# A change to a kernel

A Trainium2 kernel in raw Bass. Each change is traced through the code before it is run; then its result is given, and at the end why.

## The inputs

From the reference program:

~~~python
kernel_name = 'mk_flamingo_gated_d2_seqx_r8_68eb39'
~~~

The reference program's inputs, by name, type and shape:

~~~text
x: float32 [16, 256, 128]
ctx_1024: float32 [16, 1601, 128]
mask_BxS2_bf1: bool [16, 1601]
mask_Bx1xSxS2_ik1: int32 [16, 1, 256, 1601]
g_xattn: float32 [2]
g_ffn: float32 [2]
L0_xattn_Wq: float32 [128, 128]
L0_xattn_bq: float32 [128]
L0_xattn_Wk: float32 [128, 128]
L0_xattn_bk: float32 [128]
L0_xattn_Wv: float32 [128, 128]
L0_xattn_bv: float32 [128]
L0_xattn_Wo: float32 [128, 128]
L0_xattn_bo: float32 [128]
L0_ffn_W_fc: float32 [512, 128]
L0_ffn_ln_w: float32 [512]
L0_ffn_ln_b: float32 [512]
L0_ffn_W_proj: float32 [128, 512]
L1_xattn_Wq: float32 [128, 128]
L1_xattn_Wk: float32 [128, 128]
L1_xattn_Wv: float32 [128, 128]
L1_xattn_Wo: float32 [128, 128]
L1_xattn_bo: float32 [128]
L1_ffn_router_w: float32 [128, 8]
L1_ffn_w1: float32 [8, 128, 256]
L1_ffn_w3: float32 [8, 128, 256]
L1_ffn_w2: float32 [8, 256, 128]
~~~

## The kernel

This version passes the check below. Parts that the changes do not touch are left out, as marked.

~~~python
from contextlib import ExitStack
import concourse.bass as bass
from concourse import mybir
from concourse.alu_op_type import AluOpType as ALU
B, S, D = 16, 256, 128
S2 = 1601
H, DH = 16, 8
P = 128
QT = S // P
KT = -(-S2 // P)
S2P = KT * P
NT = B * QT
FF = 512
NE, FE = 8, 256
HP = H // 2
# ... lines 16 to 18 left out
ROWS_OF_HEADS = 2 * DH
MAX_ROW = NPROD * ROWS_OF_HEADS
BIAS_ROW = MAX_ROW + 6
SCALE = float(DH) ** -0.5
# ... lines 23 to 30 left out
ACT = mybir.ActivationFunctionType
AX = mybir.AxisListType
GROUPS = HP // 2
UNITS = GROUPS * KT * 2
HALF = UNITS // 2
KW = (401, 400, 400, 400)
KO = (0, 401, 801, 1201)
CHUNKS = HP * 2 * QT * 4
# ... lines 39 to 45 stand in the diff
def unit(u):
    g, r = divmod(u, 2 * KT)
    return g, r // 2, 2 * g + r % 2, r % 2
AT_EPI = (6, 9)
# ... lines 50 to 63 stand in the diff
        if x_in is not None:
            dve.wait_ge(x_in, 16)
        for t in range(NT):
            nc.vector.bn_stats(bn[:, t, :], x[:, QT + t, :])
        dve.drain()
        for t in range(NT):
            nc.vector.bn_aggr(mv[:, t, :], bn[:, t, :])
        dve.drain()
        nc.vector.tensor_scalar(ve[:], mv[:, :, 1], LN_EPS, None, ALU.add).then_inc(ve_ready, 1)
        dve.wait_ge(rstd_ready, 1)
    def on_gpsimd(pool):
# ... lines 75 to 77 left out
        nc.gpsimd.tensor_tensor(rstd[:], ve[:], minus_half[:], ALU.pow).then_inc(rstd_ready, 1)
    return on_vector, on_gpsimd
def attention(nc, layer, x, stats, ident, ident_bf, head_of, row_of, d, scratch):
    first = layer == 0
    with ExitStack() as ctx:
        def sb(name, shape, dt):
            return ctx.enter_context(nc.sbuf_tensor(f"a{layer}_{name}", shape, dt))
        def pb(name, shape, dt=F32):
            return ctx.enter_context(nc.psum_tensor(f"a{layer}_{name}", shape, dt))
        def sem(name):
            return ctx.enter_context(nc.semaphore(f"a{layer}_{name}"))
        bn, mv, ve, rstd, minus_half = stats
        kx = sb("kx", [P, 2, HP, S2P], BF16)
        qx = sb("qx", [P, 2, HP, 2, S], BF16)
        vx = sb("vx", [P, 2, KT, H, DH + 1], F32)
# ... lines 93 to 96 left out
        qf = sb("qf", [P, 2, S], F32)
        qr = sb("qr", [P, 2, S], F32)
        qparts = sb("qparts", [P, 3, 2, S], BF16)
        probs = sb("probs", [P, NPB, 2 * S], F32)
        outT = sb("outT", [P, GROUPS, S], F32)
        attn = sb("attn", [P, QT, D], F32)
        attnT = sb("attnT", [P, S], F32)
        rsum = sb("rsum", [P, QT, H], F32)
        step = sb("step", [P, QT, D], F32)
        xn = sb("xn", [P, QT, D], F32)
        xnT = sb("xnT", [P, S], F32)
        mx = sb("mx", [P, QT, HP, 2, 4], F32)
        nm = sb("nm", [P, QT, HP // 2, 2], F32)
        nr = sb("nr", [P, QT, HP // 2, 2], F32)
        nparts = sb("nparts", [P, QT, HP // 2, 2, 3], BF16)
# ... lines 112 to 117 left out
        tgate = sb("tgate", [P, 1], F32)
# ... lines 119 to 123 left out
            keep = sb("keep", [P, S2], BF16)
            all_keep = sb("all_keep", [B, S2], U8)
            ones_kept = sb("ones_kept", [B, S2], BF16)
            bias = sb("bias", [B + 1, S2P], BF16)
        else:
            mask_in = sb("mask_in", [P, QT, S2], I32)
            mbias = sb("mbias", [P, 2, QT, S2], BF16)
            mbiasT = sb("mbiasT", [P, 2, KT, S], BF16)
# ... lines 132 to 138 stand in the diff
        x_in = sem("x_in")
        zeroed = sem("zeroed")
        zeros_kept = sem("zeros_kept")
        bias_ready = sem("bias_ready")
        ready = sem("ready")
        ve_ready, rstd_ready = sem("ve_ready"), sem("rstd_ready")
        scores_ready = sem("scores_ready")
# ... lines 146 to 154 left out
        group_copied = sem("group_copied")
# ... lines 156 to 164 left out
        kr_ready = sem("kr_ready")
        kmid_ready = sem("kmid_ready")
        ksplit = sem("ksplit")
        qhi_ready = sem("qhi_ready")
        qr_ready = sem("qr_ready")
        qmid_ready = sem("qmid_ready")
        qsplit = sem("qsplit")
# ... lines 172 to 177 stand in the diff
        NPARTS_DMA = 16 * (2 * NPROD + 2)
        with nc.Block() as block:
            stats_dve, stats_pool = layer_norm_stats(nc, block, x, bn, mv, ve, rstd, minus_half,
                                                     ve_ready, rstd_ready, x_in if first else None)
            @block.sync
            def _(sp):
                n = 0
                if first:
                    sp.dma_start(x[:, QT:, :], d["x"].rearrange("b (t p) c -> p (b t) c", p=P)).then_inc(x_in, 16)
# ... lines 187 to 197 left out
                for par in range(2):
                    sp.dma_start(qscr[par, 3].rearrange("p c q -> (p c) q"), qparts[:, 0].rearrange("p j q -> p (j q)"))\
                      .then_inc(zeros_kept, 16)
                if first:
                    sp.wait_ge(bias_ready, 1)
                    sp.dma_start(bscr, bias[:, :]).then_inc(zeros_kept, 16)
                    sp.dma_start(keepscr, ones_kept[:, :]).then_inc(zeros_kept, 16)
                    sp.wait_ge(zeros_kept, 64)
                else:
                    sp.wait_ge(zeros_kept, 32)
# ... lines 208 to 215 stand in the diff
                nc.vector.memset(qparts[:], 0.0).then_inc(zeroed, 1)
                if first:
                    nc.vector.memset(bias[:], 0.0)
                    dve.drain()
                    nc.vector.memset(bias[:, S2:S2P], PADDED)
                    dve.wait_ge(loaded, 16 * 10)
                    nc.vector.tensor_copy(ones_kept[:, :], all_keep[:, :])
                    nc.vector.tensor_scalar(bias[0:B, 0:S2], all_keep[:, :], -1.0, -MASKED,
                                            ALU.add, ALU.mult)
                    dve.drain()
                    nc.vector.tensor_scalar(bq2[:, :], head_of[:, :], bq[:, 0:1], None, ALU.mult)\
# ... lines 227 to 232 left out
            def _(act):
                act.wait_ge(loaded, 16 * (10 if first else 6))
                nc.scalar.activation(tgate[:, :], gate[:, :], ACT.Tanh)
            @block.gpsimd
            def _(pool):
                nc.gpsimd.memset(qx[:], 0.0)
                nc.gpsimd.memset(vx[:], 0.0)
# ... lines 240 to 242 left out
                nc.gpsimd.memset(vx[:, :, 0:KT - 1, :, DH:DH + 1], 1.0)
                pool.drain()
                nc.gpsimd.memset(vx[0:S2 - (KT - 1) * P, :, KT - 1, :, DH:DH + 1], 1.0)
# ... lines 246 to 254 left out
        def pe_body(par, exp, mx_on, prep, vals, epi):
            nxt = 1 - par
# ... lines 257 to 261 left out
            def qk(u):
                g, t, p, _ = unit(u)
                out = scores[u % NSB][:, :]
                mm = nc.tensor.matmul(out, kx[:, par, p, t * P:(t + 1) * P], qx[:, par, p, :, :],
                                      start=True, stop=first)
                if not first:
                    mm = nc.tensor.matmul(out, ident_bf[:, :],
                                          mbiasT[:, par, t:t + 1, :].broadcast_to([P, 2, S]),
                                          start=False, stop=True)
                mm.then_inc(scores_ready, 1)
            def values(u, of=par):
                g, t, p, a = unit(u)
                if t == 0 and a == 0:
                    if g == 0:
                        pe.wait_ge(group_copied, GROUPS - 1)
                    if g >= 2:
# ... lines 278 to 284 stand in the diff
                        mm.then_inc(half_done, 1)
                mm.then_inc(probs_used if u < UNITS - LAG else tail_used, 1)
            def chunk(n):
                p, j, qt, c = n // 16, n // 8 % 2, n // 4 % 2, n % 4
                if n == 0:
                    pe.wait_ge(parts_in[0], NPARTS_DMA)
                    pe.sem_inc(parts_in[0], -NPARTS_DMA)
                if n == CHUNKS // 2:
                    pe.wait_ge(parts_in[1], NPARTS_DMA)
                    pe.sem_inc(parts_in[1], -NPARTS_DMA)
                if n >= NRB:
                    pe.wait_ge(rowmax_read, n - NRB + 1)
                nc.tensor.matmul(rowmax[n % NRB][:, 0:KW[c]], qx[:, nxt, p, j, qt * P:(qt + 1) * P],
                                 kx[:, nxt, p, KO[c]:KO[c] + KW[c]], start=True, stop=True)\
                    .then_inc(rowmax_ready, 1)
                if not exp and n in (1, CHUNKS // 2 + 1):
                    pe.drain().then_inc(half_done, 1)
            def put_maxima(par_of, half, waits):
                pe.wait_ge(nparts_ready, waits)
                shared_free()
                for p in range(HP // 2):
                    for qt in range(QT):
                        o = (p * QT + qt) * P
                        mm = nc.tensor.transpose(shared_bf[0:6, o:o + P],
                                                 nparts[:, qt, p, :, :], ident_bf[:, :])
                mm.then_inc(shared_act, 1)
            nmax = [0]
            for u in range(UNITS):
                if epi and u < LAG:
# ... lines 314 to 316 left out
                if exp and u >= LAG:
                    pe.wait_ge(probs_ready, u - LAG + 1)
                if exp:
                    qk(u)
                if mx_on:
                    for n in chunks_at(u, 0):
                        chunk(n)
                if epi and u < LAG:
                    values(UNITS - LAG + u, nxt)
                if exp and u >= LAG:
                    values(u - LAG)
                if mx_on:
                    for n in chunks_at(u, 1):
                        chunk(n)
                if epi and u == AT_EPI[0]:
                    pe.wait_ge(group_copied, GROUPS)
                    pe.sem_inc(group_copied, -GROUPS)
                if epi and u in AT_EPI:
                    qt = AT_EPI.index(u)
                    shared_free()
                    for g in range(GROUPS):
                        mm = nc.tensor.transpose(shared[:, g * P:(g + 1) * P],
                                                 outT[:, g, qt * P:(qt + 1) * P], ident[:, :])
                    mm.then_inc(shared_dve, 1)
                if exp and u == AT_MAX_B:
                    nmax[0] += 1
                    put_maxima(par, 1, nmax[0])
                if epi and u == AT_EPI_T:
                    pe.wait_ge(attn_ready, 1)
                    shared_free()
                    for qt in range(QT):
                        mm = nc.tensor.transpose(shared[:, qt * P:(qt + 1) * P], attn[:, qt, :], ident[:, :])
                    mm.then_inc(shared_act, 1)
                if epi and u == AT_EPI_W:
                    shared_free()
                    for qt in range(QT):
                        mm = nc.tensor.matmul(shared[:, qt * P:(qt + 1) * P],
                                              attnT[:, qt * P:(qt + 1) * P], wo[:, :], start=True, stop=True)
                    mm.then_inc(shared_dve, 1)
                if prep and u == AT_XN:
                    pe.wait_ge(xn_ready, 1)
                    shared_free()
                    for qt in range(QT):
                        mm = nc.tensor.transpose(shared[:, qt * P:(qt + 1) * P], xn[:, qt, :], ident[:, :])
                    mm.then_inc(shared_act, 1)
                if prep and u == AT_Q:
                    shared_free()
                    nc.tensor.matmul(shared[:, 0:S], wq[:, :], xnT[:, :], start=True, stop=True)\
                        .then_inc(shared_act, 1)
                if prep and u in AT_KP:
                    i = AT_KP.index(u)
                    if i == 0:
                        pe.wait_ge(ctx_in[par], 16)
                        pe.sem_inc(ctx_in[par], -16)
                    shared_free()
                    nc.tensor.matmul(shared[:, 0:KW[i]], wk[:, :], ctxT[:, par, KO[i]:KO[i] + KW[i]],
                                     start=True, stop=True).then_inc(shared_act, 1)
                if mx_on and u == AT_MAX_A:
                    nmax[0] += 1
                    put_maxima(nxt, 0, nmax[0])
                if vals and u in AT_V:
                    shared_free()
                    for t in range(*VT[AT_V.index(u)]):
                        w = min(P, S2 - t * P)
                        o = t % 4 * P
                        mm = nc.tensor.matmul(shared[0:w, o:o + D], ctxT[:, nxt, t * P:t * P + w],
                                              wv[:, :], start=True, stop=True)
                    mm.then_inc(shared_act, 1)
                if vals and not first and u in AT_MASK:
                    shared_free()
                    for t in range(*VT[AT_MASK.index(u)]):
                        w = min(P, S2 - t * P)
                        for qt in range(QT):
                            o = (t % 4 * QT + qt) * P
                            mm = nc.tensor.transpose(shared_bf[0:w, o:o + P],
                                                     mbias[:, nxt, qt, t * P:t * P + w], ident_bf[:, :])
                    mm.then_inc(shared_act, 1)
            if mx_on and not exp:
                pe.drain().then_inc(half_done, 1)
            if exp:
                pe.sem_inc(probs_ready, -(UNITS - LAG))
            if mx_on:
                pe.wait_ge(rowmax_read, CHUNKS)
                pe.sem_inc(rowmax_read, -CHUNKS)
# ... lines 401 to 403 left out
            if nmax[0]:
                pe.sem_inc(nparts_ready, -nmax[0])
            if epi:
                pe.sem_inc(attn_ready, -1)
            if prep:
                pe.sem_inc(xn_ready, -1)
        def act_body(par, exp, mx_on, prep, vals, epi):
            nxt = 1 - par
# ... lines 412 to 415 left out
            def put_maxima(par_of, half, i):
# ... lines 417 to 419 left out
                ins = nc.scalar.activation(
                    qx[MAX_ROW:BIAS_ROW, par_of, 4 * half + 2 * pp:4 * half + 2 * pp + 2, j, :],
                    shared_bf[0:6, 512 * pp:512 * (pp + 1)].rearrange("r (p q) -> r p q", q=S), ACT.Copy,
                    scale=row_of[0:6, j:j + 1])
                if i == 3:
                    ins.then_inc(shared_read, 1)
            def group(g):
                if g < GROUPS - 1:
                    act.wait_ge(probs_used, 2 * KT * (g + 1))
# ... lines 429 to 435 stand in the diff
            for u in range(UNITS):
                if exp:
                    act.wait_ge(scores_ready, u + 1)
                    if u >= NPB:
                        act.wait_ge(probs_used, u - NPB + 1)
                    elif epi and u:
                        act.wait_ge(tail_used, u)
                    nc.scalar.activation(probs[:, u % NPB, :], scores[u % NSB][:, :], ACT.Exp, scale=SCALE)\
                        .then_inc(probs_ready if u < UNITS - LAG else tail_ready, 1)
                if epi and u == NPB - 1:
                    group(GROUPS - 1)
                if exp and u > LAG + 1 and (u - LAG - 1) % (2 * KT) == 2 * KT - 1:
                    group((u - LAG - 1) // (2 * KT))
                if exp and AT_MAX_B <= u < AT_MAX_B + 4:
                    put_maxima(par, 1, u - AT_MAX_B)
                if epi and u == AT_EPI_T:
                    shared_full()
                    nc.scalar.copy(attnT[:, :], shared[:, 0:S]).then_inc(shared_read, 1)
                if prep and u == AT_XN:
                    shared_full()
                    nc.scalar.copy(xnT[:, :], shared[:, 0:S]).then_inc(shared_read, 1)
                if prep and u == AT_Q:
                    shared_full()
                    for j in range(2):
                        ins = nc.scalar.activation(qf[:, j, :], shared[:, 0:S], ACT.Identity,
                                                   scale=head_of[:, j:j + 1], bias=bq2[:, j:j + 1])
                    ins.then_inc(shared_read, 1)
                if prep and u == AT_Q_HI:
# ... lines 464 to 466 left out
                    nc.scalar.copy(qparts[:, 0], qf[:, :, :]).then_inc(qhi_ready, 1)
                if prep and u == AT_Q_MID:
                    act.wait_ge(qr_ready, 1)
                    act.sem_inc(qr_ready, -1)
                    nc.scalar.copy(qparts[:, 1], qr[:, :, :]).then_inc(qmid_ready, 1)
                if prep and u in AT_KP:
                    i = AT_KP.index(u)
# ... lines 474 to 478 left out
                if prep and AT_K_HI <= u < AT_K_HI + 4:
                    i = u - AT_K_HI
# ... lines 481 to 483 left out
                    ins = nc.scalar.copy(kparts[:, 0, KO[i]:KO[i] + KW[i]], kf[:, KO[i]:KO[i] + KW[i]])
                    if i == 3:
                        ins.then_inc(khi_ready, 1)
                if prep and AT_K_MID <= u < AT_K_MID + 4:
                    i = u - AT_K_MID
# ... lines 489 to 491 left out
                    ins = nc.scalar.copy(kparts[:, 1, KO[i]:KO[i] + KW[i]], kr[:, KO[i]:KO[i] + KW[i]])
                    if i == 3:
                        ins.then_inc(kmid_ready, 1)
                if mx_on and AT_MAX_A <= u < AT_MAX_A + 4:
                    put_maxima(nxt, 0, u - AT_MAX_A)
                if vals and u in AT_V:
                    a, b = VT[AT_V.index(u)]
                    w = min(P, S2 - a * P)
                    shared_full()
                    nc.scalar.copy(vx[0:w, nxt, a:b, :, 0:DH],
                                   shared[0:w, 0:(b - a) * D].rearrange("k (t h e) -> k t h e", h=H, e=DH))\
                        .then_inc(shared_read, 1)
                if vals and not first and u in AT_MASK:
                    a, b = VT[AT_MASK.index(u)]
                    w = min(P, S2 - a * P)
                    shared_full()
                    nc.scalar.copy(mbiasT[0:w, nxt, a:b, :],
                                   shared_bf[0:w, 0:(b - a) * S].rearrange("k (t q) -> k t q", q=S))\
                        .then_inc(shared_read, 1)
            if exp:
                act.sem_inc(scores_ready, -UNITS)
            if rounds[0]:
                act.sem_inc(shared_act, -rounds[0])
        def dve_body(par, exp, mx_on, prep, vals, epi, b):
            nxt = 1 - par
            rounds = [0]
# ... lines 518 to 537 stand in the diff
                        p, j, qt, c = n // 16, n // 8 % 2, n // 4 % 2, n % 4
                        dve.wait_ge(rowmax_ready, n + 1)
                        src, dst = rowmax[n % NRB][:, 0:KW[c]], mx[:, qt, p, j, c:c + 1]
                        if first:
                            nc.vector.tensor_reduce(dst, src, AX.X, ALU.max).then_inc(rowmax_read, 1)
                        else:
                            if n == 0:
                                dve.wait_ge(mbias_ready, 1)
                                dve.sem_inc(mbias_ready, -1)
# ... lines 547 to 554 stand in the diff
                    full = shared[:, :].rearrange("q (h e) -> q h e", e=32)
                    nc.vector.reciprocal(rsum[:, qt, :], full[:, :, DH])
                    dve.drain()
                    o = attn[:, qt, :].rearrange("q (h e) -> q h e", e=DH)
                    ins = nc.vector.tensor_tensor(o, full[:, :, 0:DH],
                                                  rsum[:, qt, :].unsqueeze(2).broadcast_to([P, H, DH]), ALU.mult)
                    ins.then_inc(shared_read, 1)
                    dve.drain()
                    if first:
                        ins = nc.vector.tensor_tensor(attn[:, qt, :], attn[:, qt, :], bv[:, :], ALU.add)
                        if qt == 1:
                            ins.then_inc(attn_ready, 1)
# ... lines 567 to 596 stand in the diff
                pool.sem_inc(mask_landed, -16)
                pool.wait_ge(mbias_free, 1)
                pool.sem_inc(mbias_free, -1)
                for qt in range(QT):
# ... lines 601 to 606 stand in the diff
            pool.wait_ge(qmid_ready, 1)
            pool.sem_inc(qmid_ready, -1)
            nc.gpsimd.tensor_tensor(qparts[:, 2], qr[:, :, :], qparts[:, 1], ALU.subtract).then_inc(qsplit, 1)
            pool.wait_ge(kf_ready, 1)
            pool.sem_inc(kf_ready, -1)
            if first:
                pool.wait_ge(mask_landed, 16)
                pool.sem_inc(mask_landed, -16)
                nc.gpsimd.tensor_tensor(kf[:, :], kf[:, :], keep[:, :], ALU.mult).then_inc(km_ready, 1)
            pool.wait_ge(khi_ready, 1)
            pool.sem_inc(khi_ready, -1)
            if first:
                pool.drain()
            nc.gpsimd.tensor_tensor(kr[:, :], kf[:, :], kparts[:, 0, :], ALU.subtract).then_inc(kr_ready, 1)
            pool.wait_ge(kmid_ready, 1)
            pool.sem_inc(kmid_ready, -1)
            pool.drain()
            nc.gpsimd.tensor_tensor(kparts[:, 2, :], kr[:, :], kparts[:, 1, :], ALU.subtract).then_inc(ksplit, 1)
        def sp_body(par, exp, mx_on, prep, vals, epi, b):
            if prep:
                sp.dma_start(ctxT[:, par, :], d["ctxT"][bass.ds(b + 2, 1)].rearrange("a p k -> p (a k)"))\
                    .then_inc(ctx_in[par], 16)
                if first:
                    sp.dma_start(keep[:, :], keepscr[bass.ds(b + 2, 1), :].broadcast_to([P, S2]))\
                        .then_inc(mask_landed, 16)
                else:
                    sp.dma_start(mask_in[:, :, :], d["mask"][bass.ds(b + 2, 1)]
# ... lines 634 to 636 left out
                sp.dma_start(qscr[par, 0:3].rearrange("s p c q -> (p c) s q"),
# ... lines 638 to 640 left out
                sp.dma_start(kscr[par].rearrange("s p c k -> (p c) s k"), kparts[:, :, :]).then_inc(staged, 16)
# ... lines 642 to 644 left out
            for half in range(2):
                if exp or mx_on:
                    sp.wait_ge(half_done, half + 1)
                if prep:
                    ps = slice(4 * half, 4 * half + 4)
                    for i in range(NPROD):
                        rows = slice(i * ROWS_OF_HEADS, (i + 1) * ROWS_OF_HEADS)
                        sp.dma_start(kx[rows, par, ps, 0:S2], kscr[par, K_PARTS[i], ps].rearrange("p c k -> c p k"))\
                            .then_inc(parts_in[half], 16)
                        sp.dma_start(qx[rows, par, ps].rearrange("c p j q -> c p (j q)"),
                                     qscr[par, Q_PARTS[i], ps].rearrange("p c q -> c p q"))\
                            .then_inc(parts_in[half], 16)
                    sp.dma_start(qx[MAX_ROW:BIAS_ROW, par, ps].rearrange("c p j q -> c p (j q)"),
                                 qscr[par, 3, ps, 0:6].rearrange("p c q -> c p q")).then_inc(parts_in[half], 16)
                    row = bass.ds(b + 2, 1) if first else slice(B, B + 1)
                    sp.dma_start(kx[BIAS_ROW:BIAS_ROW + 1, par, ps, :],
                                 bscr[row, :].unsqueeze(1).broadcast_to([1, 4, S2P]))\
                        .then_inc(parts_in[half], 16)
            if exp:
                sp.sem_inc(half_done, -2)
            elif mx_on:
# ... lines 666 to 668 left out
        before = [(-2, dict(exp=0, mx_on=0, prep=1, vals=0, epi=0)),
                  (-1, dict(exp=0, mx_on=1, prep=1, vals=1, epi=0))]
        steady = dict(exp=1, mx_on=1, prep=1, vals=1, epi=1)
        after = [(B - 2, dict(exp=1, mx_on=1, prep=0, vals=1, epi=1)),
                 (B - 1, dict(exp=1, mx_on=0, prep=0, vals=0, epi=1)),
                 (B, dict(exp=0, mx_on=0, prep=0, vals=0, epi=1))]
        def whole(eng, body, with_batch):
            def one(b, par, flags):
                if with_batch:
                    body(par, b=b, **flags)
                else:
                    body(par, **flags)
            for b, flags in before:
                one(b, b % 2, flags)
            with eng.Fori(0, (B - 2) // 2) as i:
                for par in range(2):
                    one(i * 2 + par, par, steady)
            for b, flags in after:
                one(b, b % 2, flags)
        with nc.Block() as block:
            @block.tensor
            def _(eng):
                nonlocal pe
                pe = eng
                pe.sem_inc(probs_used, UNITS - LAG)
                whole(eng, pe_body, False)
            @block.scalar
            def _(eng):
                nonlocal act
                act = eng
                act.sem_inc(tail_ready, LAG)
                act.sem_inc(group_copied, GROUPS - 1)
                whole(eng, act_body, False)
            @block.vector
            def _(eng):
                nonlocal dve
                dve = eng
                whole(eng, dve_body, True)
            @block.gpsimd
            def _(eng):
# ... lines 709 to 715 stand in the diff
                sp = eng
                sp.sem_inc(parts_free, 1)
                whole(eng, sp_body, True)
                sp.drain()
def ternary_ffn(nc, x, stats, ident, d):
    FC = FF // P
    LANES = 4
    with ExitStack() as ctx:
        def sb(name, shape, dt=F32):
            return ctx.enter_context(nc.sbuf_tensor(f"f0_{name}", shape, dt))
        def sem(name):
            return ctx.enter_context(nc.semaphore(f"f0_{name}"))
        bn, mv, ve, rstd, minus_half = stats
# ... lines 729 to 739 left out
        tgate = sb("tgate", [P, 1])
        xn = sb("xn", [P, LANES, D])
# ... lines 742 to 749 left out
        pa = [ctx.enter_context(nc.psum_tensor(f"f0_pa{i}", [P, 512], F32)) for i in range(LANES)]
        pb = [ctx.enter_context(nc.psum_tensor(f"f0_pb{i}", [P, 512], F32)) for i in range(LANES)]
# ... lines 752 to 754 left out
        xn_ready = sem("xn_ready")
# ... lines 756 to 766 left out
        with nc.Block() as block:
            stats_dve, stats_pool = layer_norm_stats(nc, block, x, bn, mv, ve, rstd, minus_half,
# ... lines 769 to 777 left out
            def _(pe):
# ... lines 779 to 782 left out
                with pe.Fori(0, NT // LANES):
                    for i in range(LANES):
                        pe.wait_ge(xn_ready, i + 1)
                        nc.tensor.transpose(pa[i][:, 0:P], xn[:, i, :], ident[:, :]).then_inc(xnT_ready, 1)
                    for i in range(LANES):
                        pe.wait_ge(xnT_copied, i + 1)
                        nc.tensor.matmul(pb[i][:, :], xnT[:, i, :], w[0][:, :], start=True, stop=True)\
                            .then_inc(fc_ready, 1)
                    for i in range(LANES):
                        pe.wait_ge(hn_ready, i + 1)
                        for c in range(FC):
                            mm = nc.tensor.transpose(pa[i][:, c * P:(c + 1) * P],
                                                     hn[:, i, c * P:(c + 1) * P], ident[:, :])
                        mm.then_inc(hT_ready, 1)
                    for i in range(LANES):
                        pe.wait_ge(hT_copied, i + 1)
                        for c in range(FC):
                            mm = nc.tensor.matmul(pb[i][:, 0:D], hT[:, i, c, :], w[1][:, c, :],
                                                  start=(c == 0), stop=(c == FC - 1))
                        mm.then_inc(proj_ready, 1)
                    pe.wait_ge(proj_read, LANES)
                    for s in (xn_ready, xnT_copied, hn_ready, hT_copied, proj_read):
                        pe.sem_inc(s, -LANES)
            @block.scalar
            def _(act):
                act.wait_ge(loaded, 80)
                nc.scalar.activation(tgate[:, :], gate[:, :], ACT.Tanh)
                with act.Fori(0, NT // LANES):
                    for i in range(LANES):
                        act.wait_ge(xnT_ready, i + 1)
                        nc.scalar.copy(xnT[:, i, :], pa[i][:, 0:P]).then_inc(xnT_copied, 1)
                    for i in range(LANES):
                        act.wait_ge(fc_ready, i + 1)
                        nc.scalar.activation(h[:, i, :], pb[i][:, :], ACT.Gelu).then_inc(gelu_ready, 1)
                    for i in range(LANES):
                        act.wait_ge(hT_ready, i + 1)
                        for c in range(FC):
                            ins = nc.scalar.activation(hT[:, i, c, :], pa[i][:, c * P:(c + 1) * P], ACT.Identity,
                                                       scale=lw[:, c:c + 1], bias=lb[:, c:c + 1])
                        ins.then_inc(hT_copied, 1)
# ... lines 823 to 833 left out
            def normalise(dve, i):
                dve.wait_ge(hrs_ready, i + 1)
                nc.vector.tensor_scalar(hn[:, i, :], h[:, i, :], hmv[:, i, 0:1], hrs[:, i:i + 1],
                                        ALU.subtract, ALU.mult).then_inc(hn_ready, 1)
            @block.vector
            def _(dve):
                nc.vector.memset(ones[:], 1.0)
                dve.wait_ge(loaded, 80)
                for i in range(2):
                    nc.vector.tensor_reduce(part[:, i:i + 1], flat[i], AX.X, ALU.add, apply_absolute_value=True)
                dve.drain().then_inc(mag_ready, 1)
                dve.wait_ge(sums_ready, 1)
                nc.vector.tensor_scalar(gam[:, :], pa[0][:, 0:2], 1.0 / (D * FF), GAMMA_EPS, ALU.mult, ALU.add)
# ... lines 847 to 849 left out
                for i in range(2):
                    nc.vector.tensor_scalar(mag[:, i, :], flat[i], rgam[:, i:i + 1], 0.5, ALU.mult, ALU.is_gt)
                    nc.vector.tensor_scalar(neg[:, i, :], flat[i], rgam[:, i:i + 1], -0.5, ALU.mult, ALU.is_lt)
                dve.drain()
                for i in range(2):
                    nc.vector.tensor_tensor(flat[i], mag[:, i, :], neg[:, i, :], ALU.subtract)
                dve.drain().then_inc(w_ready, 1)
                stats_dve(dve)
                with dve.Fori(0, NT // LANES) as n:
                    for i in range(LANES):
                        t = n * LANES + i
                        nc.vector.tensor_scalar(xn[:, i, :], x[:, bass.ds(t + QT, 1), :].rearrange("p a c -> p (a c)"),
                                                mv[:, bass.ds(t, 1), 0], rstd[:, bass.ds(t, 1)],
                                                ALU.subtract, ALU.mult).then_inc(xn_ready, 1)
                    for i in range(LANES):
# ... lines 865 to 869 left out
                        nc.vector.tensor_scalar(hve[:, i:i + 1], hmv[:, i, 1:2], LN_EPS, None, ALU.add)\
# ... lines 871 to 874 left out
                    for i in range(LANES):
                        dve.wait_ge(proj_ready, i + 1)
                        at = x[:, bass.ds(n * LANES + i + QT, 1), :].rearrange("p a c -> p (a c)")
                        nc.vector.scalar_tensor_tensor(out=at, in0=pb[i][:, 0:D], scalar=tgate[:, 0:1], in1=at,
                                                       op0=ALU.mult, op1=ALU.add).then_inc(proj_read, 1)
                    for s in (gelu_ready, hrs_ready, proj_ready):
                        dve.sem_inc(s, -LANES)
def expert_ffn(nc, x, stats, ident, d, out):
    TT = 4
# ... lines 884 to 886 left out
    with ExitStack() as ctx:
        def sb(name, shape, dt=F32):
            return ctx.enter_context(nc.sbuf_tensor(f"f1_{name}", shape, dt))
        def pb(name):
            return ctx.enter_context(nc.psum_tensor(f"f1_{name}", [P, 512], F32))
        def sem(name):
            return ctx.enter_context(nc.semaphore(f"f1_{name}"))
        bn, mv, ve, rstd, minus_half = stats
# ... lines 895 to 900 left out
        tgate = sb("tgate", [P, 1])
        xn = sb("xn", [P, TT, D])
# ... lines 903 to 909 left out
        both = sb("both", [P, TT])
# ... lines 911 to 917 left out
        pt = pb("pt")
        pg = [pb("pg0"), pb("pg1")]
        pu = [pb("pu0"), pb("pu1")]
        po = [pb("po0"), pb("po1")]
        loaded = sem("loaded")
        ve_ready, rstd_ready = sem("ve_ready"), sem("rstd_ready")
        xn_ready = sem("xn_ready")
# ... lines 925 to 940 left out
        with nc.Block() as block:
            stats_dve, stats_pool = layer_norm_stats(nc, block, x, bn, mv, ve, rstd, minus_half,
                                                     ve_ready, rstd_ready)
            @block.sync
            def _(sp):
# ... lines 946 to 952 left out
                with sp.Fori(0, NG // 2) as n:
                    for k in range(2):
                        sp.wait_ge(res_ready, k + 1)
                        sp.dma_start(out_v[:, bass.ds((n * 2 + k) * TT, TT), :], res[:, k]).then_inc(stored[k], 16)
# ... lines 957 to 962 left out
            def _(pe):
                pe.wait_ge(loaded, 96)
                with pe.Fori(0, NG):
                    pe.wait_ge(xn_ready, 1)
                    for i in range(TT):
                        mm = nc.tensor.transpose(pt[:, i * P:(i + 1) * P], xn[:, i, :], ident[:, :])
                    mm.then_inc(xnT_ready, 1)
                    pe.wait_ge(xnT_copied, 1)
                    for i in range(TT):
                        mm = nc.tensor.matmul(pt[:, i * NE:(i + 1) * NE], xnT[:, i * P:(i + 1) * P], router[:, :],
                                              start=True, stop=True)
                    mm.then_inc(logits_ready, 1)
                    for e in range(NE + 1):
# ... lines 976 to 983 left out
                        if e > 0:
# ... lines 985 to 988 left out
                            for i in range(TT):
                                for c in range(FC):
                                    mm = nc.tensor.matmul(po[f % 2][:, i * P:(i + 1) * P],
                                                          hT[:, (f * FC + c) % 4, i * P:(i + 1) * P],
                                                          w2[:, f, c, :], start=(c == 0), stop=(c == FC - 1))
                            mm.then_inc(expert_ready, 1)
                    pe.wait_ge(expert_read, NE)
                    pe.sem_inc(xn_ready, -1)
# ... lines 997 to 1000 left out
            def _(act):
                act.wait_ge(loaded, 96)
                nc.scalar.activation(tgate[:, :], gate[:, :], ACT.Tanh)
                with act.Fori(0, NG):
                    act.wait_ge(xnT_ready, 1)
                    nc.scalar.copy(xnT[:, :], pt[:, :]).then_inc(xnT_copied, 1)
# ... lines 1007 to 1022 left out
            def tiles(dve, n, half):
                for i in range(TT):
                    t = n * TT + i
                    ins = nc.vector.tensor_scalar(xn[:, i, :], x[:, bass.ds(t + QT, 1), :].rearrange("p a c -> p (a c)"),
                                                  mv[:, bass.ds(t, 1), 0], rstd[:, bass.ds(t, 1)],
                                                  ALU.subtract, ALU.mult)
                ins.then_inc(xn_ready, 1)
# ... lines 1030 to 1037 left out
                nc.vector.tensor_tensor(eq[:], eq[:], below[:, :, :].unsqueeze(1).broadcast_to([P, TT, NE, NE]), ALU.mult)
                dve.drain()
                nc.vector.tensor_tensor(gt[:], gt[:], eq[:], ALU.add)
                dve.drain()
                nc.vector.tensor_reduce(rank[:], gt[:], AX.X, ALU.add)
# ... lines 1043 to 1045 left out
                nc.vector.tensor_tensor(picked[:], sel[:], logits[:], ALU.mult)
                dve.drain()
                nc.vector.tensor_reduce(both[:], picked[:], AX.X, ALU.add)
                dve.drain()
                nc.vector.scalar_tensor_tensor(out=lead[:], in0=logits[:], scalar=2.0,
                                               in1=both[:, :].unsqueeze(2).broadcast_to([P, TT, NE]),
                                               op0=ALU.mult, op1=ALU.subtract).then_inc(lead_ready, 1)
                for e in range(NE + 1):
                    for c in range(FC if e < NE else 0):
# ... lines 1055 to 1057 left out
                        if k == 2:
                            dve.wait_ge(th_ready, 1)
                            nc.vector.tensor_scalar(th[:], th[:], 0.5, 0.5, ALU.mult, ALU.add)
                            dve.drain()
                            nc.vector.tensor_tensor(comb[:], th[:], sel[:], ALU.mult)
# ... lines 1063 to 1065 left out
                        nc.vector.tensor_tensor(hT[:, k % 4, :], pu[k % 2][:, :], sg[:, k % 2, :], ALU.mult)\
                            .then_inc(hidden_ready, 1)
                        dve.drain().then_inc(sg_used, 1)
                    if e > 0:
                        f = e - 1
                        dve.wait_ge(expert_ready, f + 1)
                        for i in range(TT):
                            src, dst, wt = po[f % 2][:, i * P:(i + 1) * P], acc[:, i, :], comb[:, i, f:f + 1]
                            if f == 0:
                                ins = nc.vector.tensor_scalar(dst, src, wt, None, ALU.mult)
                            else:
                                ins = nc.vector.scalar_tensor_tensor(out=dst, in0=src, scalar=wt, in1=dst,
                                                                     op0=ALU.mult, op1=ALU.add)
                        ins.then_inc(expert_read, 1)
                        dve.drain()
                dve.wait_ge(res_free, half + 1)
                nc.vector.scalar_tensor_tensor(out=res[:, half], in0=acc[:], scalar=tgate[:, 0:1],
                                               in1=x[:, bass.ds(n * TT + QT, TT), :], op0=ALU.mult, op1=ALU.add)\
# ... lines 1084 to 1090 left out
            def _(dve):
# ... lines 1092 to 1094 left out
                with dve.Fori(0, NG // 2) as n:
                    for half in range(2):
                        tiles(dve, n * 2 + half, half)
                    dve.sem_inc(res_free, -2)
def flamingo(nc, d, out):
    with ExitStack() as ctx:
        def sb(name, shape, dt=F32):
            return ctx.enter_context(nc.sbuf_tensor(name, shape, dt))
        x = sb("x", [P, NT + QT, D])
        stats = (sb("bn", [P, NT, 6]), sb("mv", [P, NT, 2]), sb("ve", [P, NT]), sb("rstd", [P, NT]),
# ... lines 1105 to 1109 left out
        kscr = nc.dram_tensor("key_parts", [2, 3, HP, 2 * DH, S2], BF16, kind="Internal").ap()
        qscr = nc.dram_tensor("query_parts", [2, 4, HP, 2 * DH, 2 * S], BF16, kind="Internal").ap()
# ... lines 1112 to 1114 left out
        with nc.Block() as block:
# ... lines 1116 to 1122 left out
            def _(dve):
                nc.vector.memset(x[:, 0:QT, :], 0.0)
# ... lines 1125 to 1175 left out
~~~

## The check

Each version is built for the chip and then run in the instruction-level simulator with its race detector on. The run must end, and the outputs must be finite and agree with the reference within bounds. A version can fail by a data race, a semaphore race, a deadlock, NaN or inf, wrong values, a read of memory that it has not written, or a refusal by the build. The simulator fills memory that was never written with NaN and refuses most reads of bytes that still belong to an earlier tile. The race detector takes semaphore waits and drains, with what follows from them, as order. Queue order serves between TensorE's matmuls and transposes, except in the row-tile case below; on another engine it does not order a compute instruction's write after an earlier compute instruction's read, whatever the distance. It also counts as data races, when nothing orders them, two engines on one PSUM bank and 32-partition quadrant, reads included; two matmuls from different row tiles of one tiling mode into one bank and quadrant; and two Pool instructions in which different Q7 cores both read or both write the same 16 partitions, the cores being counted from each operand's start partition. A wait on an engine's compute instruction covers its earlier compute instructions. Most reads of SBUF or PSUM bytes last written under another tensor's name are refused, padding included.

## Change 1, to the kernel above

~~~diff
--- before.py
+++ after.py
@@ -39,7 +39,7 @@
 LAG = 3
 NSB = 3
 NPB = 4
-NRB = 2
+NRB = 3
 def chunks_at(u, after=None):
     return [n for n in range(CHUNKS) if n * 203 // CHUNKS // 2 == u
             and after in (None, n * 203 // CHUNKS % 2)]
@@ -50,14 +50,18 @@
 AT_MAX_B = 12
 AT_EPI_T = 18
 AT_EPI_W = 21
+AT_NORM = (13, 15)
 AT_XN = 25
 AT_Q = 28
 AT_KP = (31, 34, 37, 40)
-AT_MAX_A = 54
-AT_V = (60, 63, 66, 69)
-AT_MASK = (72, 76, 80, 84)
+AT_MAX_A = 57
+AT_V = (60, 64, 68, 71)
+AT_MASK = (74, 78, 82, 86)
+SPLIT = 5
+HALF_MAX = 50
+assert all(n >= CHUNKS // 2 for u in range(HALF_MAX + 1, UNITS) for n in chunks_at(u))
 AT_Q_HI, AT_Q_MID = 30, 36
-AT_K_HI, AT_K_MID = 44, 56
+AT_K_HI, AT_K_MID = 44, 63
 VT = ((0, 4), (4, 8), (8, 12), (12, 13))
 def layer_norm_stats(nc, block, x, bn, mv, ve, rstd, minus_half, ve_ready, rstd_ready, x_in=None):
     def on_vector(dve):
@@ -132,7 +136,7 @@
             masked = sb("masked", [P, 2, KW[0]], BF16)
         rowmax = [pb(f"rowmax{i}", [P, 512]) for i in range(NRB)]
         scores = [pb(f"scores{i}", [P, 512]) for i in range(NSB)]
-        pv = [pb(f"pv{i}", [P, 512]) for i in range(2)]
+        sums = pb("sums", [P, 2, S])
         shared = pb("shared", [P, 512])
         shared_bf = shared[:, :].bitcast(BF16)
         loaded = sem("loaded")
@@ -172,6 +176,8 @@
         staged = sem("staged")
         parts_free = sem("parts_free")
         xn_ready = sem("xn_ready")
+        step_ready = sem("step_ready")
+        step_added = sem("step_added")
         attn_ready = sem("attn_ready")
         nparts_ready = sem("nparts_ready")
         kscr, qscr, bscr, keepscr = scratch
@@ -208,8 +214,7 @@
             @block.vector
             def _(dve):
                 nc.vector.memset(kx[:], 0.0)
-                nc.vector.memset(pv[0][:], 0.0)
-                nc.vector.memset(pv[1][:], 0.0)
+                nc.vector.memset(sums[:], 0.0)
                 nc.vector.memset(probs[:], 1.0)
                 nc.vector.memset(outT[:], 1.0)
                 dve.drain()
@@ -278,7 +283,7 @@
                         pe.wait_ge(group_copied, g - 1)
                 for j in range(2):
                     row = 32 * (2 * a + j)
-                    mm = nc.tensor.matmul(pv[g % 2][row:row + DH + 1, 0:S], vx[:, of, t, 2 * p + j, :],
+                    mm = nc.tensor.matmul(sums[row:row + DH + 1, g % 2, :], vx[:, of, t, 2 * p + j, :],
                                           probs[:, u % NPB, j * S:(j + 1) * S],
                                           start=(t == 0), stop=(t == KT - 1), skip_group_check=True)
                     if j == 0 and u in (HALF - LAG + 1, UNITS - LAG - 1):
@@ -429,7 +434,7 @@
                 else:
                     act.wait_ge(tail_used, LAG)
                     act.sem_inc(tail_used, -LAG)
-                nc.scalar.copy(outT[:, g, :], pv[g % 2][:, 0:S]).then_inc(group_copied, 1)
+                nc.scalar.copy(outT[:, g, :], sums[:, g % 2, :]).then_inc(group_copied, 1)
             if epi:
                 act.wait_ge(probs_used, UNITS - LAG)
                 act.sem_inc(probs_used, -(UNITS - LAG))
@@ -518,20 +523,19 @@
             def shared_full():
                 rounds[0] += 1
                 dve.wait_ge(shared_dve, rounds[0])
-            def split_maxima(half):
-                dve.drain()
-                nc.vector.tensor_reduce(nm[:], mx[:, :, 4 * half:4 * half + 4, :, :], AX.X, ALU.max, negate=True)
-                dve.drain()
-                nc.vector.tensor_copy(nparts[:, :, :, :, 0], nm[:])
-                dve.drain()
-                nc.vector.tensor_tensor(nr[:], nm[:], nparts[:, :, :, :, 0], ALU.subtract)
-                dve.drain()
-                nc.vector.tensor_copy(nparts[:, :, :, :, 1], nr[:])
-                dve.drain()
-                nc.vector.tensor_tensor(nparts[:, :, :, :, 2], nr[:], nparts[:, :, :, :, 1], ALU.subtract)\
-                    .then_inc(nparts_ready, 1)
-            if exp:
-                split_maxima(1)
+            def split_maxima(half, i):
+                dve.drain()
+                if i == 0:
+                    nc.vector.tensor_reduce(nm[:], mx[:, :, 4 * half:4 * half + 4, :, :], AX.X, ALU.max, negate=True)
+                elif i == 1:
+                    nc.vector.tensor_copy(nparts[:, :, :, :, 0], nm[:])
+                elif i == 2:
+                    nc.vector.tensor_tensor(nr[:], nm[:], nparts[:, :, :, :, 0], ALU.subtract)
+                elif i == 3:
+                    nc.vector.tensor_copy(nparts[:, :, :, :, 1], nr[:])
+                else:
+                    nc.vector.tensor_tensor(nparts[:, :, :, :, 2], nr[:], nparts[:, :, :, :, 1], ALU.subtract)\
+                        .then_inc(nparts_ready, 1)
             for u in range(UNITS):
                 if mx_on:
                     for n in chunks_at(u):
@@ -547,8 +551,10 @@
                             nc.vector.tensor_tensor_reduce(masked[:, n % 2, 0:KW[c]], src,
                                                            mbias[:, nxt, qt, KO[c]:KO[c] + KW[c]], 1.0, PADDED, ALU.add, ALU.max, dst)\
                                 .then_inc(rowmax_read, 1)
-                    if CHUNKS // 2 - 1 in chunks_at(u):
-                        split_maxima(0)
+                if mx_on and HALF_MAX <= u < HALF_MAX + SPLIT:
+                    split_maxima(0, u - HALF_MAX)
+                if exp and u < SPLIT:
+                    split_maxima(1, u)
                 if epi and u in AT_EPI:
                     qt = AT_EPI.index(u)
                     shared_full()
@@ -567,30 +573,39 @@
                     elif qt == 1:
                         dve.drain().then_inc(attn_ready, 1)
                 if epi and u == AT_EPI_W:
+                    dve.wait_ge(step_added, 1)
+                    dve.sem_inc(step_added, -1)
                     shared_full()
                     nc.vector.tensor_tensor(step[:], shared[:, 0:S].rearrange("q (t c) -> q t c", t=QT),
                                             bo[:, :].unsqueeze(1).broadcast_to([P, QT, D]), ALU.add)\
                         .then_inc(shared_read, 1)
-                    dve.drain()
-                    at = x[:, bass.ds(b * QT, QT), :]
-                    nc.vector.scalar_tensor_tensor(out=at, in0=step[:], scalar=tgate[:, 0:1], in1=at,
-                                                   op0=ALU.mult, op1=ALU.add)
-                if prep and u == AT_EPI_W + 1:
-                    for qt in range(QT):
-                        ins = nc.vector.tensor_scalar(xn[:, qt, :],
-                                                      x[:, bass.ds((b + 3) * QT + qt, 1), :].rearrange("p a c -> p (a c)"),
-                                                      mv[:, bass.ds((b + 2) * QT + qt, 1), 0],
-                                                      rstd[:, bass.ds((b + 2) * QT + qt, 1)],
-                                                      ALU.subtract, ALU.mult)
-                    ins.then_inc(xn_ready, 1)
+                    dve.drain().then_inc(step_ready, 1)
+                if prep and u in AT_NORM:
+                    qt = AT_NORM.index(u)
+                    ins = nc.vector.tensor_scalar(xn[:, qt, :],
+                                                  x[:, bass.ds((b + 3) * QT + qt, 1), :].rearrange("p a c -> p (a c)"),
+                                                  mv[:, bass.ds((b + 2) * QT + qt, 1), 0],
+                                                  rstd[:, bass.ds((b + 2) * QT + qt, 1)],
+                                                  ALU.subtract, ALU.mult)
+                    if qt == QT - 1:
+                        ins.then_inc(xn_ready, 1)
             if rounds[0]:
                 dve.sem_inc(shared_dve, -rounds[0])
             if mx_on:
                 dve.sem_inc(rowmax_ready, -CHUNKS)
                 if not first:
                     dve.drain().then_inc(mbias_free, 1)
-        def pool_body(par, exp, mx_on, prep, vals, epi):
+        def pool_body(par, exp, mx_on, prep, vals, epi, b):
+            def residual():
+                pool.wait_ge(step_ready, 1)
+                pool.sem_inc(step_ready, -1)
+                at = x[:, bass.ds(b * QT, QT), :]
+                nc.gpsimd.tensor_scalar(step[:], step[:], tgate[:, 0:1], None, ALU.mult)
+                pool.drain()
+                nc.gpsimd.tensor_tensor(at, at, step[:], ALU.add).then_inc(step_added, 1)
             if not prep:
+                if epi:
+                    residual()
                 return
             if not first:
                 pool.wait_ge(mask_landed, 16)
@@ -601,6 +616,8 @@
                     ins = nc.gpsimd.tensor_scalar(mbias[:, par, qt, :], mask_in[:, qt, :], 0.0, MASKED,
                                                   ALU.is_equal, ALU.mult)
                 ins.then_inc(mbias_ready, 1)
+            if epi:
+                residual()
             pool.wait_ge(qhi_ready, 1)
             pool.sem_inc(qhi_ready, -1)
             nc.gpsimd.tensor_tensor(qr[:, :, :], qf[:, :, :], qparts[:, 0], ALU.subtract).then_inc(qr_ready, 1)
@@ -709,7 +726,8 @@
                 nonlocal pool
                 pool = eng
                 pool.sem_inc(mbias_free, 2)
-                whole(eng, pool_body, False)
+                pool.sem_inc(step_added, 1)
+                whole(eng, pool_body, True)
             @block.sync
             def _(eng):
                 nonlocal sp
~~~

### Trace

1. The hunks in order.
 - `NRB` goes from 2 to 3: one more rowmax PSUM bank.
 - The slot constants move; `AT_NORM`, `SPLIT` and `HALF_MAX` are new.
 - `pv[0]` and `pv[1]` become one PSUM tensor `sums` of [P, 2, S].
 - Semaphores `step_ready` and `step_added` are new.
 - The memset switches to `sums[:]`, `values` and `group` to `sums[..., g % 2, :]`.
 - `split_maxima` is cut into five pieces, one per unit: half 1 at u 0 to 4, half 0 at u 50 to 54.
 - The residual add into `x` moves from the vector engine to Pool as `residual()`.
 - The `xn` normalisation moves to u 13 and 15.
 - Pool's body takes `b`, and `step_added` starts at 1.

2. PSUM space. `sums` holds 2*256 fp32 = 2048 bytes per partition, exactly one bank. Rowmax takes 3, scores 3, sums 1, shared 1: eight of eight banks. The build has room, and each matmul still stays inside one bank.

3. Constants. HP = 8, GROUPS = 4, KT = 13, UNITS = 104, CHUNKS = 8*2*2*4 = 128. For n = 63, 63*203 = 12789, //128 = 99, //2 = 49. For n = 64, 12992//128 = 101, //2 = 50. So every half-0 chunk is read by u = 49, the new assert holds, and `split_maxima(0, 0)` at u = 50 follows them on the vector queue behind its own `dve.drain()`.

4. Rowmax with three slots. PE waits `rowmax_read >= n - NRB + 1`. For n = 3 that is 1, meaning chunk 0 was read, and slot 3 % 3 = 0 is the one reused. For n = 127 it is 125, which is chunk 124, slot 1, equal to 127 % 3. The wait matches the slot.

5. Do the split pieces overwrite `nparts` under a PE read? PE transposes half 1 at u = 12; half 0 is rewritten at u = 51. By then the vector engine has waited on `rowmax_ready` for chunks that PE issued after u = 12, and matmuls complete in order. The next half 1 rewrite, at u = 1 of the following batch, comes after the wait for chunk 127, later than PE's transposes at u = 57. Counts: half 1 gives `nparts_ready` 1, half 0 gives 2, as `nmax` asks. In batch B - 1 only half 1 runs, and `nmax[0]` is 1. Consistent.

6. The residual handshake. The vector engine waits `step_added >= 1` (initially 1 from Pool), takes it down, writes `step`, and `dve.drain().then_inc(step_ready, 1)`. Pool waits `step_ready`, scales `step`, drains, adds into `x`, and increments `step_added`. The second trip's write to `step` waits for that increment. Pool touches only SBUF operands, and both instructions keep the same 16-partition split per core. `x[b*QT .. b*QT+1]` against the reads `x[(b+3)*QT + qt]` are different rows. Pool calls `residual()` before `qhi_ready`, whose copy on ACT is at u = 30, while `step` is at u = 21, so no cycle appears.

7. `xn` at u = 13 and 15: can it overwrite `xn` while PE still transposes the previous one from u = 25? In steady batches the vector engine waits `shared_dve` at u = 6 and 9, set by later PE instructions, and rowmax waits add to that. Batch -1 has chunks, so `rowmax_ready` gives the order there. Closed.

8. Now `sums`. Before the change, the two group parities sat in different banks. Now they share one bank, on the same partitions. Does anything keep ACT's copy of group g apart from PE's writes for group g + 1? The relevant lines on PE are:
 - `if g == 0: pe.wait_ge(group_copied, GROUPS - 1)`
 - `if g >= 2: pe.wait_ge(group_copied, g - 1)`

 These waits protect reuse of the same parity, two groups back. For g = 1 there is no wait at all.

9. Run group 0 to group 1 by hand. `unit(26)` gives g = 1, t = 0, p = 2, a = 0. PE issues `values(26)` in trip u = 29, after `probs_ready >= 27` and after `qk(29)`. It writes `sums[0:9, 1, :]` and `sums[32:41, 1, :]`, quadrants 0 and 1. ACT in trip 29 waits `scores_ready >= 30` (set by `qk(29)`) and `probs_used >= 26`, does exp(29), then since (29 - 4) % 26 == 25 calls `group(0)`, which waits `probs_used >= 26`. That covers `values(25)` but not `values(26)`. The copy reads `sums[:, 0, :]`, all four quadrants.

10. Is an order supplied another way? From copy to matmul: `values(26)` needs only exp(26), and the next PE items `values(27)`, `values(28)`, `values(29)` need exp(27), exp(28), exp(29), all issued before the copy. From matmul to copy: ACT's last `probs_used` wait is 26, one short of `values(26)`. So the copy and those matmuls are unordered both ways. The omitted lines 257 to 261 and 314 to 316 lie outside the printed `values` and the loop body that orders these two; the printed waits decide it.

11. Does it occur sooner? In the first steady trip, ACT at u = 3 runs exp(3) and then `group(3)`, reading `sums[:, 1, :]` after `tail_used >= 3`. PE at u = 3 runs `values(0)`, which writes `sums[..., 0, :]` after `group_copied >= 3`. That value is already met by `act.sem_inc(group_copied, GROUPS - 1)`, before `group(3)` has copied. So the conflict is there from the first steady batch, and again at every group change.

12. Does it matter that the columns are disjoint? The Trainium skill's PSUM page says that a TensorE write and a ScalarE read in one bank and quadrant collide even on different addresses, and that guarding must be by bank and quadrant. The check states the same rule, reads included.

13. The `start=True` flag clears bits across the whole bank and quadrant. The group g + 1 start follows the last matmul of group g in the same quadrant (the t = 12 units precede), so no open accumulation loses its bits. Values alone would survive this; only the collision remains.

14. Weighing. Space, counts, the split, the residual handshake and `xn` hold together on the printed lines. The fault is the merged `sums` bank: ACT's group copies and PE's next-group matmuls lack any order, first at u = 3 of the first steady batch. It depends on no particular schedule, since the detector looks for missing order. The forecast is a data race by PSUM bank conflict.

Verdict before the run: it fails with a data race (chance of passing: 4 in 100).

### Result

The version failed with a data race.

~~~text
PsumBankConflict: PSUM bank conflict (core 0): Activation READ(a0_sums) and the earlier PE WRITE(a0_sums) both use PSUM bank 6, partitions 0-31, and nothing orders them: the earlier instruction is PE instruction #187 and engine Activation is only synchronized with PE instructions through #177.
Prior Instruction I-592 :  PE Matmult out=[dt.float32@a0_sums_set:[[512, 9], [1, 256]]] in=[dt.float32@a0_probs_set+1024:[[2048, 128], [1, 256]], dt.float32@a0_vx_set+144:[[3744, 128], [1, 9]]] start_tensor_calc=False stop_tensor_calc=False tile_size=(128, 32) tile_position=(0, 0) 
Current Instruction I-3397 : ACT TensorCopy out=[dt.float32@a0_outT_set+768:[[1024, 128], [1, 256]]] in=[dt.float32@a0_sums_set+256:[[512, 128], [1, 256]]]  update:S[a0_group_copied]++1
  Fil
~~~

## Trying a fix

Step 11 found this fault. Activation's read at `a0_sums` +256 into outT +768 is `group(3)`; PE's write from probs +1024 and vx +144 is `values(2)`, columns 0 to 255 of bank 6. PE must await the preceding group's copy at every change. The message is cut after "Fil".

~~~diff
--- before.py
+++ after.py
@@ -278,8 +278,5 @@
                 g, t, p, a = unit(u)
                 if t == 0 and a == 0:
-                    if g == 0:
-                        pe.wait_ge(group_copied, GROUPS - 1)
-                    if g >= 2:
-                        pe.wait_ge(group_copied, g - 1)
+                    pe.wait_ge(group_copied, g if g else GROUPS)
                 for j in range(2):
                     row = 32 * (2 * a + j)
~~~

Each copy already follows its group's last matmul; now the next group's first matmul follows that copy. Counts fit: `group(3)` brings 4 at u = 3, u = 6 takes 4 away, and u = 29, 55 and 81 bring 1, 2 and 3. PE issues `qk(u)` before waiting, so Activation can reach each copy without a cycle. The remaining risk is a left-out wait, or a second fault in the moved slots or the residual handshake. Chance of passing: 88 in 100.

The patched version failed with a data race.

~~~text
RaceCondition: Single-core race (core 0)
WRITE(a1_masked) without proper synchronization with prior op WRITE(a1_masked) which is DVE instruction #2779, but this WRITE is only synchronized with DVE instructions through #2778.
Prior Instruction I-12177 : DVE TENSOR_TENSOR_REDUCE_ADD_MAX out=[dt.bfloat16@a1_masked_set:[[802, 128], [1, 401]], dt.float32@a1_mx_set:[[128, 128], [1, 1]]] in=[dt.float32@a1_rowmax0_set:[[512, 128], [1, 401]], dt.bfloat16@a1_mbias_set:[[6404, 128], [1, 401]], -1329227995784916000000000000000000000, 1] isa_opcode=174 verify=True op_name=TENSOR_TENSOR_REDUCE_ADD_MAX rd1_en=True subdim=0 shape=CustomDveShape.TTSS imm2=0.0 row=1 perf_max=0 stateful=False 
[cut]
~~~

### A second try, on top of the first

The first fault no longer shows; another that it hid does. In layer 1 DVE #2779 writes `a1_masked` slot 0 from `a1_rowmax0` with mx offset 0, which is chunk 0. The current instruction is cut; likely it is chunk 2, since `masked[:, n % 2, ...]` returns to slot 0 there. Its only order came through PE: at `NRB` 2, chunk 2's matmul waited for `rowmax_read` 1. At `NRB` 3 the test `n >= NRB` skips that wait, and a later chunk n waits only for chunk n - 3. The line `NRB = 3` set this off, since `masked` kept two slots. It needs as many slots as rowmax: chunk n then reuses chunk n - 3's, which PE's wait covers. A drain per chunk would serve too, but ties the vector engine down.

~~~diff
--- before.py
+++ after.py
@@ -134,5 +134,5 @@
             mbias = sb("mbias", [P, 2, QT, S2], BF16)
             mbiasT = sb("mbiasT", [P, 2, KT, S], BF16)
-            masked = sb("masked", [P, 2, KW[0]], BF16)
+            masked = sb("masked", [P, NRB, KW[0]], BF16)
         rowmax = [pb(f"rowmax{i}", [P, 512]) for i in range(NRB)]
         scores = [pb(f"scores{i}", [P, 512]) for i in range(NSB)]
@@ -546,5 +546,5 @@
                                 dve.wait_ge(mbias_ready, 1)
                                 dve.sem_inc(mbias_ready, -1)
-                            nc.vector.tensor_tensor_reduce(masked[:, n % 2, 0:KW[c]], src,
+                            nc.vector.tensor_tensor_reduce(masked[:, n % NRB, 0:KW[c]], src,
                                                            mbias[:, nxt, qt, KO[c]:KO[c] + KW[c]], 1.0, PADDED, ALU.add, ALU.max, dst)\
                                 .then_inc(rowmax_read, 1)
~~~

Chunk n waits on a matmul that followed `rowmax_read` n - 2, so chunk n - 3's write to the slot is finished. Across batches PE's wait for `rowmax_read` 128 gives the order. The third slot costs 802 bytes per partition; the SBUF total rests partly on left-out tensors, but seems to have room. Layer 0 raised no race before this one, so the remaining risk is mostly layer 1's mask path. Chance of passing: 86 in 100.

The patched version passed the check.

The run confirms that one wait per group change and `NRB` slots of `masked` close both races, and that the third slot fits in SBUF; nothing was run on a chip. The patch cures both faults and keeps `NRB = 3` and `sums`. It gives up the overlap of `group(g)`'s copy with the next group's first matmuls. The SBUF estimate guessed at left-out tensors. The second message is cut before its current instruction, so chunk 2 remains inferred. No printed line reads `masked`, so on the printed code the second race changes no value, and its part of the patch only gives the check the order it asks for.

## Why change 1 failed

The check forbids a TensorE write and a ScalarE read in one PSUM bank and quadrant without order, even at disjoint columns, as the Trainium skill's PSUM page does. By that page an actual overlap on a chip raises `PSUM_COLLISION` and mostly returns wrong data to the reader (not run). Before the change `pv[0]` and `pv[1]` lay in different banks, so waits for the same parity sufficed.

The second rule is the check's own: off the TensorE queue, two writes of the same bytes need a semaphore or a drain between them. Two `masked` slots had that order only while `NRB` was 2.

The trace in hindsight. Step 11 decided the first fault: the initial 3 in `group_copied` lets group 0 start before `group(3)` has copied. The message names `values(2)` at PE u = 5; step 11's `values(0)` is equally unordered.

Step 10 is false that lines 314 to 316 lie outside "the loop body": they are inside the loop, under `if epi and u < LAG:`. The message settles that they give no order here. No message named the group 0 to 1 pair of step 9.

Step 4 is right about the rowmax slots, but stops there: `masked[:, n % 2, ...]` relied on the same wait and kept two slots. Step 14's "The fault is the merged `sums` bank" therefore names one fault of two. The residual, split and `xn` changes, cleared in steps 5 to 7, stay in the patched version.

To carry over. When two double-buffered PSUM tensors are packed into one bank, check the evacuating engine's copy of one half against matmuls into the other half wherever they share a 32-partition quadrant. Waits written for reuse of the same half do not order that pair, and a semaphore's initial value may already satisfy them. When a ring of buffers is deepened, look for every other buffer whose slot count leaned on the old depth.
